# Transformer layer: attention over strided-convolution keys, ternary feed-forward with low-rank term

A Trainium2 kernel in raw Bass, and a series of changes to it. Each change is traced through the code, then its result is given.

The kernel records every instruction and every semaphore wait in one Python pass into five engine queues, and a block then issues each queue on its engine. Slices of 1024 tokens are layer-normalised, transposed into `xnT`, convolved with stride 2 into `xd` and projected to keys and values; `split` writes keys and queries as three bf16 parts, which go through DRAM into the 96 product rows of `keys` and `queries`. Score maxima are computed ahead of use and enter the score matmul through rows 96 to 98, so scalar can take the exponential straight from PSUM while tensor accumulates values and row sums. `chunk_tail` then applies the output projection, the second layer norm and the squared-ReLU feed-forward, whose ternary weights are built during the attention steps. Each instruction that is given a counter returns a (semaphore, count) mark, and buffers are reused behind waits that cover their last readers.

## The inputs

The reference program's inputs, by name, type and shape:

~~~text
L0_attn_x: float32 [1, 4096, 256]
L0_attn_q_w: float32 [256, 256]
L0_attn_q_b: float32 [256]
L0_attn_k_w: float32 [256, 256]
L0_attn_k_b: float32 [256]
L0_attn_v_w: float32 [256, 256]
L0_attn_v_b: float32 [256]
L0_attn_conv_w: float32 [256, 1, 3]
L0_attn_conv_b: float32 [256]
L0_attn_out_w: float32 [256, 256]
L0_attn_out_b: float32 [256]
L0_ffn_fast_b: float32 [16, 16]
L0_ffn_w_fc: float32 [1024, 256]
L0_ffn_w_proj: float32 [256, 1024]
L0_ffn_u: float32 [1024, 16]
L0_ffn_v: float32 [16, 256]
L0_ffn_gate: float32 []
~~~

## The kernel

This version passes the check below.

~~~python
import struct
from contextlib import ExitStack
import concourse.bass as bass
from concourse import mybir
F32 = mybir.dt.float32
BF16 = mybir.dt.bfloat16
ALU = mybir.AluOpType
ACT = mybir.ActivationFunctionType
AX_X = mybir.AxisListType.X
P = 128
BANK = 512
LN_EPS = 1e-5
SCALE_MIN = 1e-5
PARTS = 3
Q_PART = (0, 0, 0, 1, 1, 2)
K_PART = (0, 1, 2, 0, 1, 0)
MINUS_ONES = struct.unpack("<f", struct.pack("<I", 0xBF80BF80))[0]
def build_layer(nc, x, q_wT, q_b, k_wT, k_b, v_wT, v_b, conv_w, conv_b, o_wT, o_b,
                fast_bT, w_fc, w_proj, uT, v_lr, gate, ident_f, out):
    N, C = x.shape
    NK = N // 2
    D = 16
    H = C // D
    KC = C // P
    F = w_fc.shape[0]
    FT = F // P
    R = uT.shape[0]
    G = 4
    NG = H // G
    CH = BANK
    NCH = N // CH
    QT = CH // P
    NB = NCH * NG
    KT = NK // P
    SPLIT = len(Q_PART) * D
    ROWS = SPLIT + PARTS
    VW = D + 1
    SC = 1024
    NSC = N // SC
    SK = SC // 2
    ST = SC // P
    LEAD = 4
    SLOTS = 4
    RING = 2 * G
    SCALE = float(D) ** -0.5
    with ExitStack() as ctx:
        queue = {name: [] for name in ("tensor", "vector", "scalar", "gpsimd", "sync")}
        def counter(name):
            return {"sem": ctx.enter_context(nc.semaphore(name)), "count": 0}
        def do(engine, issue, sig=None, by=1):
            queue[engine].append((issue, sig, by))
            if sig is None:
                return None
            sig["count"] += by
            return sig["sem"], sig["count"]
        def wait(engine, *marks):
            for mark in marks:
                if mark is not None:
                    queue[engine].append((lambda e, m=mark: e.wait_ge(m[0], m[1]), None, 0))
        def issue_all(name, e):
            for issue, sig, by in queue[name]:
                ins = issue(e)
                if sig is not None:
                    ins.then_inc(sig["sem"], by)
        def sb(name, shape, dt=F32):
            return ctx.enter_context(nc.sbuf_tensor(name, shape, dt))
        keys = sb("keys", [ROWS, H, NK], BF16)
        queries = sb("queries", [ROWS, SLOTS, G, CH], BF16)
        xnT = sb("xnT", [P, KC, 1 + N])
        values = sb("values", [P, KT, H, VW])
        ring = sb("ring", [P, RING * CH])
        probs = [ring[:, i * CH:(i + 1) * CH] for i in range(RING)]
        qw = sb("qw", [P, KC, C])
        ow = sb("ow", [P, KC, C])
        w1 = sb("w1", [P, KC, F])
        kw, vw = w1[:, 0, 0:KC * C].rearrange("p (k c) -> p k c", k=KC), \
            w1[:, 1, 0:KC * C].rearrange("p (k c) -> p k c", k=KC)
        w2_all = sb("w2_all", [P, FT * C])
        w2 = w2_all[:, :].rearrange("p (f c) -> p f c", f=FT)
        full = sb("full", [P, CH])
        rest = sb("rest", [P, CH])
        part = sb("part", [P, PARTS, CH], BF16)
        r2 = sb("r2", [P, FT * C])
        xd = r2[:, 0:KC * SK].rearrange("p (k n) -> p k n", k=KC)
        oT = sb("oT", [P, CH])
        attn_all = sb("attn_all", [P, 2 * QT * C])
        attn = attn_all[:, 0:QT * C].rearrange("p (t c) -> p t c", t=QT)
        attnT = attn_all[:, QT * C:2 * QT * C].rearrange("p (k n) -> p k n", k=KC)
        x1 = sb("x1", [P, QT, C])
        xs = [b.rearrange("p (t c) -> p t c", t=ST) for b in
              (ring[:, 0:ST * C], ring[:, ST * C:2 * ST * C], w2_all[:, :], attn_all[:, :])]
        relu = sb("relu", [P, BANK])
        mrows = sb("mrows", [P, CH], BF16)
        ow_parts = ow[:, :, :].bitcast(BF16)
        split_sets = ((full[:, :], rest[:, :], [part[:, j, :] for j in range(PARTS)]),
                      (oT[:, :], relu[:, :], [mrows[:, :], ow_parts[:, 0, :], ow_parts[:, 1, :]]))
        maxes = sb("maxes", [P, 2, QT, G, 2])
        maxs = sb("maxs", [P, QT, G])
        maxr = sb("maxr", [P, QT, G])
        mparts = sb("mparts", [P, QT, P], BF16)
        rden = sb("rden", [P, QT, G])
        stats = sb("stats", [P, ST, 6])
        meanvar = sb("meanvar", [P, ST, 2])
        rstd = sb("rstd", [P, ST])
        shift = sb("shift", [P, ST])
        half = sb("half", [P, ST])
        ident = sb("ident", [P, P])
        identb = sb("identb", [P, P], BF16)
        vb_all = sb("vb_all", [P, C])
        ob_all = sb("ob_all", [P, C])
        qb = sb("qb", [P, KC])
        qbs = sb("qbs", [P, KC])
        kb = sb("kb", [P, KC])
        cw = sb("cw", [P, KC, 3])
        cb = sb("cb", [P, KC])
        fbT = sb("fbT", [R, R])
        vlr = sb("vlr", [R, C])
        uTs = x1[0:R, :, :].rearrange("r t c -> r (t c)")
        gcol = sb("gcol", [R, 1])
        low = sb("low", [R, C])
        wstat = sb("wstat", [P, 4])
        psum = [ctx.enter_context(nc.psum_tensor(f"bank{i}", [P, BANK], F32)) for i in range(4, 8)]
        wide = [ctx.enter_context(nc.psum_tensor(f"wide{i}", [P, 2 * BANK], F32)) for i in range(2)]
        score_bank = psum[0:2]
        pv_bank, misc_bank = psum[2], psum[3]
        k_parts = nc.dram_tensor("k_parts", [PARTS, C, NK], BF16).ap()
        q_parts = nc.dram_tensor("q_parts", [2, PARTS, P, CH], BF16).ap()
        s_const = counter("s_const")
        s_const2 = counter("s_const2")
        s_x = [counter(f"s_x{i}") for i in range(NSC)]
        s_kout = [counter(f"s_kout{i}") for i in range(2 * NSC)]
        s_kin = [counter(f"s_kin{i}") for i in range(NSC)]
        s_qout = [counter(f"s_qout{i}") for i in range(2)]
        s_qin = [counter(f"s_qin{i}") for i in range(2)]
        s_ow = counter("s_ow")
        s_mrows = counter("s_mrows")
        s_xload = counter("s_xload")
        s_store = counter("s_store")
        s_w = [counter(f"s_w{i}") for i in range(2)]
        s_pool = counter("s_pool")
        s_dve = counter("s_dve")
        s_act = counter("s_act")
        s_pe = counter("s_pe")
        s_max_scores = counter("s_max_scores")
        s_max = counter("s_max")
        s_scores = counter("s_scores")
        s_exp = counter("s_exp")
        s_pv = counter("s_pv")
        def pe(issue, sig=s_pe):
            return do("tensor", issue, sig)
        def matmul(o, lhsT, rhs, start=True, stop=True, sig=None):
            return do("tensor", lambda e: e.matmul(o, lhsT, rhs, start=start, stop=stop), sig)
        def transpose(o, i, eye, sig=None):
            return do("tensor", lambda e: e.transpose(o, i, eye), sig)
        def dve(issue, sig=s_dve):
            return do("vector", issue, sig)
        def act(o, i, func, bias=0.0, scale=1.0, sig=s_act):
            if func is None:
                return do("scalar", lambda e: e.copy(o, i), sig)
            return do("scalar", lambda e: e.activation(o, i, func, bias=bias, scale=scale), sig)
        def pool(issue, sig=s_pool):
            return do("gpsimd", issue, sig)
        def dma(o, i, sig):
            return do("sync", lambda e: e.dma_start(o, i), sig, by=16)
        banks = [p[:, :] for p in psum]
        free = {}
        lent = {"banks": [0, 1, 3], "next": 0}
        def borrow():
            i = lent["banks"][lent["next"] % len(lent["banks"])]
            lent["next"] += 1
            wait("tensor", free.get(i))
            return i, banks[i]
        def give_back(i, reader):
            free[i] = reader
        def load_slice(s):
            return dma(xs[s], x[s * SC:(s + 1) * SC, :].rearrange("(t p) c -> p t c", p=P), s_x[s])
        def contraction(matrix):
            return matrix.rearrange("(k p) c -> p k c", p=P)
        x_loaded = {0: load_slice(0)}
        for dst, src in ((ident[:, :], ident_f), (cw[:, :, :], contraction(conv_w)), (cb[:, :], conv_b),
                         (kw, contraction(k_wT)), (kb[:, :], k_b),
                         (vw, contraction(v_wT)), (vb_all[:, :], v_b.rearrange("(a c) -> a c", a=1).broadcast_to([P, C])),
                         (qw[:, :, :], contraction(q_wT)), (qb[:, :], q_b)):
            consts = dma(dst, src, s_const)
        for s in range(1, NSC):
            x_loaded[s] = load_slice(s)
        for dst, src in ((ob_all[:, :], o_b.rearrange("(a c) -> a c", a=1).broadcast_to([P, C])),
                         (fbT[:, :], fast_bT), (vlr[:, :], v_lr), (uTs, uT),
                         (gcol[:, :], gate.rearrange("(a c) -> a c", a=1).broadcast_to([R, 1]))):
            late_consts = dma(dst, src, s_const2)
        pool(lambda e: e.memset(half[:, :], -0.5))
        pool(lambda e: e.memset(xnT[:, :, 0:1], 0.0))
        pool(lambda e: e.memset(mparts[:, :, :], 0.0))
        pool_consts = pool(lambda e: e.memset(values[:, :, :, D:VW], 1.0))
        pv_read = dve(lambda e: e.memset(pv_bank[:, :], 0.0))
        aggregated = [None]
        def layer_norm_stats(src, t0, tiles, ready, stats_read):
            at = slice(t0, t0 + tiles)
            wait("vector", ready, aggregated[0])
            for t in range(t0, t0 + tiles):
                mark = dve(lambda e, t=t: e.bn_stats(stats[:, t, :], src[:, t, :]))
            wait("vector", mark, stats_read)
            for t in range(t0, t0 + tiles):
                mark = dve(lambda e, t=t: e.bn_aggr(meanvar[:, t, :], stats[:, t, :]))
            aggregated[0] = mark
            wait("gpsimd", mark, pool_consts)
            mark = pool(lambda e: e.tensor_scalar(rstd[:, at], meanvar[:, at, 1], LN_EPS, None, ALU.add))
            wait("gpsimd", mark)
            mark = pool(lambda e: e.tensor_tensor(rstd[:, at], rstd[:, at], half[:, at], ALU.pow))
            wait("gpsimd", mark)
            mark = pool(lambda e: e.tensor_tensor(shift[:, at], meanvar[:, at, 0], rstd[:, at], ALU.mult))
            wait("gpsimd", mark)
            return pool(lambda e: e.tensor_scalar(shift[:, at], shift[:, at], -1.0, None, ALU.mult))
        def normalise(engine, sig, dst, src, t):
            return do(engine, lambda e: e.tensor_scalar(dst[:, t, :], src[:, t, :], rstd[:, t:t + 1],
                                                        shift[:, t:t + 1], ALU.mult, ALU.add), sig)
        split_read = [{"full": None, "parts": None} for _ in split_sets]
        def split(which, bank, ready, bias, scale, engine, sig, store, store_sig):
            i, b = bank
            whole_t, rest_t, parts = split_sets[which]
            read = split_read[which]
            wait("scalar", ready, read["full"])
            whole = act(whole_t, b, ACT.Identity, bias=bias, scale=scale)
            give_back(i, whole)
            wait(engine, whole, read["parts"])
            first = do(engine, lambda e: e.tensor_copy(parts[0], whole_t), sig)
            wait(engine, first)
            m = do(engine, lambda e: e.tensor_tensor(rest_t, whole_t, parts[0], ALU.subtract), sig)
            wait(engine, m)
            second = do(engine, lambda e: e.tensor_copy(parts[1], rest_t), sig)
            wait(engine, second)
            third = do(engine, lambda e: e.tensor_tensor(parts[2], rest_t, parts[1], ALU.subtract), sig)
            for j, mark in enumerate((first, second, third)):
                wait("sync", mark)
                stored = dma(store(j), parts[j], store_sig)
            read["full"], read["parts"] = third, stored
            return stored
        stats_read = None
        xs_read = [None] * NSC
        xd_read = None
        xnT_ready, k_ready = [], []
        def norm_slice(s):
            nonlocal stats_read
            xb = xs[s]
            mark = layer_norm_stats(xb, 0, ST, x_loaded[s], stats_read)
            wait("scalar", mark)
            for t in range(ST):
                stats_read = mark = act(xb[:, t, :], xb[:, t, :], ACT.Identity, bias=shift[:, t:t + 1],
                                        scale=rstd[:, t:t + 1])
                if t % QT == QT - 1:
                    wait("tensor", mark, consts)
                    for k in range(KC):
                        i, bank = borrow()
                        for j in range(QT):
                            m = transpose(bank[:, j * P:(j + 1) * P],
                                          xb[:, t - QT + 1 + j, k * P:(k + 1) * P], ident[:, :], s_pe)
                        wait("scalar", m)
                        at = 1 + s * SC + (t // QT) * BANK
                        got = act(xnT[:, k, at:at + BANK], bank, None)
                        give_back(i, got)
                    xs_read[s] = m
            xnT_ready.append(got)
        v_ready = None
        def keys_of_slice(s):
            wait("vector", xnT_ready[s], xd_read, consts, pool_consts)
            for k in range(KC):
                tap = [xnT[:, k, s * SC + i:s * SC + i + 2 * SK - 1:2] for i in range(3)]
                m = dve(lambda e, k=k, a=tap[1]: e.tensor_scalar(xd[:, k, :], a, cw[:, k, 1:2], cb[:, k:k + 1],
                                                                 ALU.mult, ALU.add))
                for i in (0, 2):
                    wait("vector", m)
                    m = dve(lambda e, k=k, i=i, a=tap[i]: e.scalar_tensor_tensor(
                        out=xd[:, k, :], in0=a, scalar=cw[:, k, i:i + 1], in1=xd[:, k, :],
                        op0=ALU.mult, op1=ALU.add))
            wait("tensor", m)
            for c in range(KC):
                bank = borrow()
                for k in range(KC):
                    m = matmul(bank[1], kw[:, k, c * P:(c + 1) * P], xd[:, k, :], start=(k == 0),
                               stop=(k == KC - 1), sig=s_pe)
                engine, sig = (("vector", s_dve), ("gpsimd", s_pool))[c]
                stored = split(c, bank, m, kb[:, c:c + 1], 1.0, engine, sig,
                               lambda j, c=c: k_parts[j, c * P:(c + 1) * P, s * SK:(s + 1) * SK], s_kout[2 * s + c])
                wait("sync", stored)
                hs = c * (H // KC)
                for i, j in enumerate(K_PART):
                    m = dma(keys[i * D:(i + 1) * D, hs:hs + H // KC, s * SK:(s + 1) * SK],
                            k_parts[j, c * P:(c + 1) * P, s * SK:(s + 1) * SK].rearrange("(h d) n -> d h n", d=D),
                            s_kin[s])
            k_ready.append(m)
        def values_of_slice(s):
            nonlocal xd_read, v_ready
            for pair in range(SK // P // 2):
                i, bank = borrow()
                for j in range(2):
                    o, kt = bank[:, j * C:(j + 1) * C], pair * 2 + j
                    for k in range(KC):
                        m = matmul(o, xd[:, k, kt * P:(kt + 1) * P], vw[:, k, :], start=(k == 0),
                                   stop=(k == KC - 1), sig=s_pe)
                xd_read = m
                wait("vector", m)
                kt = s * (SK // P) + pair * 2
                v_ready = dve(lambda e, kt=kt, bank=bank: e.tensor_tensor(
                    values[:, kt:kt + 2, :, 0:D], bank.rearrange("p (t h d) -> p t h d", t=2, h=H),
                    vb_all[:, :].rearrange("p (h d) -> p h d", d=D).unsqueeze(1).broadcast_to([P, 2, H, D]), ALU.add))
                give_back(i, v_ready)
        q_ready = {}
        q_stored = {}
        scores_mark = {}
        q_rows_ready = {}
        unit = {"n": 0, "max": []}
        tile = {"n": 0, "exp": []}
        quad_done = []
        oT_read = attn_read = relu_read = mrows_read = None
        def queries_of(pair):
            c, hc, par, slot = pair // KC, pair % KC, pair % 2, (2 * pair) % SLOTS
            bank = borrow()
            wait("tensor", xnT_ready[c * CH // SC])
            for k in range(KC):
                m = matmul(bank[1], qw[:, k, hc * P:(hc + 1) * P], xnT[:, k, 1 + c * CH:1 + (c + 1) * CH],
                           start=(k == 0), stop=(k == KC - 1), sig=s_pe)
            wait("sync", q_ready.get(pair - 2))
            wait("scalar", qbs_ready)
            stored = split(0, bank, m, qbs[:, hc:hc + 1], SCALE, "gpsimd", s_pool,
                           lambda j: q_parts[par, j, :, :], s_qout[par])
            wait("sync", stored, scores_mark.get(2 * pair - SLOTS + 1))
            for i, j in enumerate(Q_PART):
                m = dma(queries[i * D:(i + 1) * D, slot:slot + 2, :, :].rearrange("d b g n -> d (b g) n"),
                        q_parts[par, j, :, :].rearrange("(h d) n -> d h n", d=D), s_qin[par])
            q_ready[pair] = m
        def max_scores(b, q, g, h, j):
            n, head = unit["n"], b % NG * G + g
            bank = wide[n % 2]
            if j == 0:
                wait("tensor", q_ready[b // 2])
                if n >= 2:
                    wait("tensor", unit["max"][n - 2])
                if b == 0:
                    wait("tensor", *k_ready[NSC // 2 * h:NSC // 2 * (h + 1)])
            at = h * (NK // 2) + j * BANK
            m = matmul(bank[:, j * BANK:(j + 1) * BANK], queries[0:SPLIT, b % SLOTS, g, q * P:(q + 1) * P],
                       keys[0:SPLIT, head, at:at + BANK], sig=s_max_scores if j else None)
            if j == 1:
                unit["n"] += 1
                wait("vector", m)
                unit["max"].append(dve(lambda e: e.tensor_reduce(maxes[:, b % 2, q, g, h:h + 1], bank[:, :],
                                                                 AX_X, ALU.max), s_max))
        oT_ready = attn_ready = None
        def max_units(b):
            if b == 0:
                return [(b, q, g, h, j) for h in range(2) for q in range(QT) for g in range(G) for j in range(2)]
            return [(b, q, g, h, j) for q in range(QT) for g in range(G) for h in range(2) for j in range(2)]
        mparts_read = None
        def split_max(b):
            cols = mparts[:, :, :].rearrange("p t (g w) -> p t g w", g=G)
            mx = maxes[:, b % 2, :, :, :]
            wait("vector", unit["max"][-1], mparts_read, pool_consts)
            m = dve(lambda e: e.tensor_tensor(maxs[:, :, :], mx[:, :, :, 0], mx[:, :, :, 1], ALU.max))
            left = maxs
            for j in range(PARTS):
                wait("vector", m)
                m = dve(lambda e, j=j, a=left: e.tensor_copy(cols[:, :, :, j], a[:, :, :]))
                if j < PARTS - 1:
                    wait("vector", m)
                    m = dve(lambda e, j=j, a=left: e.tensor_tensor(maxr[:, :, :], a[:, :, :], cols[:, :, :, j],
                                                                   ALU.subtract))
                    left = maxr
            return m
        def place_max(b, ready):
            nonlocal mparts_read
            i, bank = borrow()
            turned = bank[:, 0:BANK // 2].bitcast(BF16)
            wait("tensor", ready, identb_ready)
            for q in range(QT):
                m = transpose(turned[:, q * P:(q + 1) * P], mparts[:, q, :], identb[:, :], s_pe)
            mparts_read = m
            wait("scalar", m, q_rows_ready.get(b - 1, mrows_read))
            m = act(mrows[:, :], turned, None)
            give_back(i, m)
            wait("sync", m, scores_mark.get(b - SLOTS))
            for g in range(G):
                m = dma(queries[SPLIT:ROWS, b % SLOTS, g, :], mrows[32 * g:32 * g + PARTS, :], s_mrows)
            q_rows_ready[b] = m
        def score_tile(b, kt, g):
            n, head = tile["n"], b % NG * G + g
            tile["n"] += 1
            bank = score_bank[n % 2]
            if kt == 0 and g == 0:
                wait("tensor", q_rows_ready[b], minus_ones, free.get(0), free.get(1))
            if n >= 2:
                wait("tensor", tile["exp"][n - 2])
            m = matmul(bank[:, :], keys[0:ROWS, head, kt * P:(kt + 1) * P], queries[0:ROWS, b % SLOTS, g, :],
                       sig=s_scores)
            scores_mark[b] = m
            wait("scalar", m)
            if n < RING:
                wait("scalar", xs_read[n * CH // (ST * C)])
            else:
                wait("scalar", quad_done[n // G - 2])
            tile["exp"].append(act(probs[n % RING], bank[:, :], ACT.Exp, sig=s_exp))
        def times_v(step):
            nonlocal pv_read
            b, kt = step // KT, step % KT
            wait("tensor", tile["exp"][G * step + G - 1], v_ready)
            if kt == 0:
                wait("tensor", pv_read)
            for g in range(G):
                m = matmul(pv_bank[32 * g:32 * g + VW, :], values[:, kt, b % NG * G + g, :],
                           probs[(G * step + g) % RING], start=(kt == 0), stop=(kt == KT - 1),
                           sig=s_pv if g == G - 1 else None)
            quad_done.append(m)
        def copy_sums():
            nonlocal pv_read, oT_ready
            wait("scalar", quad_done[-1], oT_read)
            oT_ready = pv_read = act(oT[:, :], pv_bank[:, :], None)
        def divide_sums(b):
            nonlocal oT_read, attn_ready
            i, bank = borrow()
            wait("tensor", oT_ready)
            for q in range(QT):
                m = transpose(bank[:, q * P:(q + 1) * P], oT[:, q * P:(q + 1) * P], ident[:, :], s_pe)
            oT_read = m
            sums = bank.rearrange("p (t g w) -> p t g w", t=QT, g=G)
            wait("vector", m, attn_read)
            m = dve(lambda e: e.reciprocal(rden[:, :, :], sums[:, :, :, D]))
            wait("vector", m)
            at = b % NG * G * D
            attn_ready = dve(lambda e: e.tensor_tensor(
                attn[:, :, at:at + G * D].rearrange("p t (g d) -> p t g d", g=G), sums[:, :, :, 0:D],
                rden[:, :, :].unsqueeze(3).broadcast_to([P, QT, G, D]), ALU.mult))
            give_back(i, attn_ready)
        w_ready = {}
        def ternary(w, t1, t2, ready):
            wait("gpsimd", ready)
            for issue in (lambda e: e.tensor_scalar(t1, w, wstat[:, 1:2], None, ALU.is_gt),
                          lambda e: e.tensor_scalar(t2, w, wstat[:, 2:3], None, ALU.is_lt),
                          lambda e: e.tensor_tensor(t1, t1, t2, ALU.subtract),
                          lambda e: e.tensor_tensor(t1, t1, w, ALU.subtract),
                          lambda e: e.tensor_tensor(w, w, t1, ALU.add),
                          lambda e: e.tensor_scalar(w, w, wstat[:, 0:1], None, ALU.mult)):
                m = pool(issue)
                wait("gpsimd", m)
            return m
        def scales(w, width, ready):
            wait("vector", ready, wstat_read[0])
            m = dve(lambda e: e.tensor_reduce(wstat[:, 3:4], w, AX_X, ALU.add, apply_absolute_value=True))
            wait("vector", m)
            m = dve(lambda e: e.tensor_scalar(wstat[:, 0:1], wstat[:, 3:4], 1.0 / width, SCALE_MIN,
                                              ALU.mult, ALU.max))
            wait("vector", m)
            dve(lambda e: e.tensor_scalar(wstat[:, 1:2], wstat[:, 0:1], 0.5, None, ALU.mult))
            return dve(lambda e: e.tensor_scalar(wstat[:, 2:3], wstat[:, 0:1], -0.5, None, ALU.mult))
        wstat_read = [None]
        def ffn_weights():
            i, bank = borrow()
            wait("tensor", late_consts)
            m = matmul(bank[0:R, 0:C], fbT[:, :], vlr[:, :], sig=s_pe)
            wait("vector", m, late_consts)
            low_ready = dve(lambda e: e.tensor_scalar(low[:, :], bank[0:R, 0:C], gcol[:, 0:1], None, ALU.mult))
            give_back(i, low_ready)
            yield
            tmp = [None, None]
            def hidden_rows(f):
                base = f % 2 * 3 * C
                w, t1, t2 = (r2[:, base + i * C:base + (i + 1) * C] for i in range(3))
                wait("sync", xd_read, tmp[f % 2])
                m = dma(w, w_fc[f * P:(f + 1) * P, :], s_w[f % 2])
                wstat_read[0] = ternary(w, t1, t2, scales(w, C, m))
                return w, wstat_read[0]
            following = hidden_rows(0)
            yield
            for f in range(FT):
                (w, m), following = following, hidden_rows(f + 1) if f + 1 < FT else None
                i, bank = borrow()
                wait("tensor", m, low_ready)
                for k in range(KC):
                    o = bank[:, k * P:(k + 1) * P]
                    matmul(o, w[:, k * P:(k + 1) * P], ident[:, :], start=True, stop=False)
                    m = matmul(o, low[:, k * P:(k + 1) * P], uTs[:, f * P:(f + 1) * P], start=False, stop=True,
                               sig=s_pe)
                tmp[f % 2] = m
                wait("scalar", m, xd_read)
                w_ready[1] = act(w1[:, :, f * P:(f + 1) * P],
                                 bank[:, 0:C].rearrange("p (k n) -> p k n", k=KC), None)
                give_back(i, w_ready[1])
                yield
            wide_w = r2[:, 0:F]
            for c in range(KC):
                wait("sync", tmp[0], tmp[1])
                ready = dma(wide_w, w_proj[c * P:(c + 1) * P, :], s_w[c % 2])
                ready = scales(wide_w, F, ready)
                for h in range(2):
                    w = wide_w[:, h * BANK:(h + 1) * BANK]
                    m = ternary(w, r2[:, F:F + BANK], r2[:, F + BANK:F + 2 * BANK], ready)
                    yield
                    yield
                    yield
                    i, bank = borrow()
                    wait("tensor", m)
                    for j in range(4):
                        m2 = transpose(bank[:, j * P:(j + 1) * P], w[:, j * P:(j + 1) * P], ident[:, :], s_pe)
                    wait("scalar", m2)
                    w_ready[2] = act(w2[:, 4 * h:4 * h + 4, c * P:(c + 1) * P],
                                     bank.rearrange("p (j n) -> p j n", j=4), None)
                    give_back(i, w_ready[2])
                wstat_read[0] = m
                tmp = [m2, m2]
                yield
            r2_read[0] = m2
        r2_read = [None]
        state = {"stored": None, "attnT": None, "relu": None}
        def chunk_tail(c):
            nonlocal attn_read, stats_read, relu_read
            last = c == NCH - 1
            HT = QT // 2
            HN = HT * P
            elementwise, ew_sig = ("vector", s_dve) if last else ("gpsimd", s_pool)
            x2 = (ring if last else r2)[:, 0:QT * C].rearrange("p (t c) -> p t c", t=QT)
            hidden = [r2[:, :], ring[:, FT * HN:2 * FT * HN] if last else r2[:, :]]
            rows = out[c * CH:(c + 1) * CH, :].rearrange("(t p) c -> p t c", p=P)
            wait("sync", state["stored"] if c else w_ready[1])
            m = dma(x1[:, :, :], x[c * CH:(c + 1) * CH, :].rearrange("(t p) c -> p t c", p=P), s_xload)
            wait("gpsimd", m, late_consts)
            x1_ready = pool(lambda e: e.tensor_tensor(
                x1[:, :, :], x1[:, :, :], ob_all[:, :].unsqueeze(1).broadcast_to([P, QT, C]), ALU.add))
            def turn(src, ready, h):
                i, bank = borrow()
                wait("tensor", ready)
                for k in range(KC):
                    for q in range(HT):
                        at = k * HN + q * P
                        m = transpose(bank[:, at:at + P], src[:, h * HT + q, k * P:(k + 1) * P], ident[:, :], s_pe)
                wait("scalar", m, state["attnT"])
                got = act(attnT[:, :, h * HN:(h + 1) * HN], bank.rearrange("p (k n) -> p k n", k=KC), None)
                give_back(i, got)
                return m, got
            turned = [None, None]
            normed = [None, None]
            for h in range(2):
                attn_read, turned[h] = turn(attn, attn_ready, h)
                yield
            for h in range(2):
                i, bank = borrow()
                wait("tensor", turned[h], ow_ready)
                for j in range(HT):
                    q = HT * h + j
                    for k in range(KC):
                        m = matmul(bank[:, j * C:(j + 1) * C], attnT[:, k, q * P:(q + 1) * P], ow[:, k, :],
                                   start=(k == 0), stop=(k == KC - 1), sig=s_pe)
                state["attnT"] = m
                tiles = x1[:, HT * h:HT * (h + 1), :]
                wait("vector", m, x1_ready)
                m = dve(lambda e, tiles=tiles, bank=bank: e.tensor_tensor(
                    tiles, bank.rearrange("p (t c) -> p t c", t=HT), tiles, ALU.add))
                give_back(i, m)
                ready = layer_norm_stats(x1, HT * h, HT, m, stats_read)
                wait(elementwise, ready, r2_read[0], quad_done[-1] if last else None)
                for q in range(HT * h, HT * (h + 1)):
                    normed[h] = normalise(elementwise, ew_sig, x2, x1, q)
                stats_read = normed[h]
                yield
            yield
            for h in range(2):
                _, turned[h] = turn(x2, normed[h], h)
                yield
            hidden_ready = [None, None]
            def widen(h):
                nonlocal relu_read
                for fp in range(FT // 2):
                    i, bank = borrow()
                    wait("tensor", turned[h], w_ready[1])
                    for j in range(2):
                        f = 2 * fp + j
                        for k in range(KC):
                            m = matmul(bank[:, j * HN:(j + 1) * HN], w1[:, k, f * P:(f + 1) * P],
                                       attnT[:, k, h * HN:(h + 1) * HN], start=(k == 0), stop=(k == KC - 1),
                                       sig=s_pe)
                    state["attnT"] = m
                    wait("scalar", m, relu_read)
                    m = act(relu[:, :], bank, ACT.Relu)
                    give_back(i, m)
                    wait(elementwise, m, r2_read[0])
                    dst = hidden[h][:, fp * BANK:(fp + 1) * BANK]
                    relu_read = hidden_ready[h] = do(
                        elementwise, lambda e, dst=dst: e.tensor_tensor(dst, relu[:, :], relu[:, :], ALU.mult), ew_sig)
                    yield
            def narrow(h):
                i, bank = borrow()
                wait("tensor", hidden_ready[h], w_ready[2])
                for j in range(HT):
                    for f in range(FT):
                        at = f * HN + j * P
                        m = matmul(bank[:, j * C:(j + 1) * C], hidden[h][:, at:at + P], w2[:, f, :],
                                   start=(f == 0), stop=(f == FT - 1), sig=s_pe)
                r2_read[0] = m
                tiles = x1[:, HT * h:HT * (h + 1), :]
                wait("vector", m)
                m = dve(lambda e, tiles=tiles, bank=bank: e.tensor_tensor(
                    tiles, bank.rearrange("p (t c) -> p t c", t=HT), tiles, ALU.add))
                give_back(i, m)
                wait("sync", m)
                state["stored"] = dma(rows[:, HT * h:HT * (h + 1), :], tiles, s_store)
            if last:
                yield from widen(0)
                yield from widen(1)
                narrow(0)
                narrow(1)
            else:
                for h in range(2):
                    yield from widen(h)
                    narrow(h)
                    yield
        units = [u for b in range(NB) for u in max_units(b)]
        per_step = len(max_units(0)) // KT
        norm_slice(0)
        wait("vector", consts)
        identb_ready = dve(lambda e: e.tensor_copy(identb[:, :], ident[:, :]))
        qbs_ready = dve(lambda e: e.tensor_scalar(qbs[:, :], qb[:, :], SCALE, None, ALU.mult))
        early = 0
        for s in range(NSC):
            if s + 1 < NSC:
                norm_slice(s + 1)
            keys_of_slice(s)
            if s == 0:
                queries_of(0)
            values_of_slice(s)
            if s in (1, 2):
                for u in units[early:early + per_step * KT // 4]:
                    max_scores(*u)
                early += per_step * KT // 4
        wait("gpsimd", *[read["full"] for read in split_read])
        minus_ones = pool(lambda e: e.memset(keys[SPLIT:ROWS, :, :].bitcast(F32), MINUS_ONES))
        wait("gpsimd", minus_ones)
        lent["banks"], lent["next"] = [3], 0
        wait("sync", split_read[1]["full"], split_read[1]["parts"])
        ow_ready = dma(ow[:, :, :], contraction(o_wT), s_ow)
        oT_read, relu_read, mrows_read = (split_read[1]["full"],) * 2 + (split_read[1]["parts"],)
        taken = per_step * KT
        for u in units[early:taken]:
            max_scores(*u)
        parts0 = split_max(0)
        place_max(0, parts0)
        stage = ffn_weights()
        for step in range(NB * KT + 1):
            b, kt = step // KT, step % KT
            if b < NB:
                target = min(per_step * (step + 1 + KT + LEAD),
                             per_step * KT + -(-per_step * KT * (step + 1) // (KT - LEAD)))
                later = units[taken:target]
                taken = target
                score_tile(b, kt, 0)
                score_tile(b, kt, 1)
                for u in later[:3]:
                    max_scores(*u)
                score_tile(b, kt, 2)
                for u in later[3:]:
                    max_scores(*u)
                score_tile(b, kt, 3)
                if kt == KT - LEAD - 1 and b + 1 < NB:
                    parts = split_max(b + 1)
                if kt == KT - LEAD + 1 and b + 1 < NB:
                    place_max(b + 1, parts)
                if kt == 1 and b % 2 == 0 and b + 2 < NB:
                    queries_of(b // 2 + 1)
                if kt == 2 and b > 0:
                    divide_sums(b - 1)
                if kt in (3, 5, 7, 9, 11, 15):
                    if kt == 3 and b % NG == 0 and b > 0:
                        for _ in stage:
                            pass
                        stage = chunk_tail(b // NG - 1)
                    next(stage, None)
            if step > 0:
                times_v(step - 1)
                if step % KT == 0:
                    copy_sums()
        banks += [w[:, j * BANK:(j + 1) * BANK] for w in wide for j in range(2)]
        lent["banks"], lent["next"] = [3, 0, 1, 4, 5, 6, 7], 0
        free.update({0: tile["exp"][-2], 1: tile["exp"][-1]})
        free.update({i: unit["max"][-1] for i in range(4, 8)})
        divide_sums(NB - 1)
        for _ in chunk_tail(NCH - 1):
            pass
        for s in s_kout + s_qout + [s_store]:
            wait("sync", (s["sem"], s["count"]))
        with nc.Block() as block:
            @block.tensor
            def _(e):
                issue_all("tensor", e)
            @block.vector
            def _(e):
                issue_all("vector", e)
            @block.scalar
            def _(e):
                issue_all("scalar", e)
            @block.gpsimd
            def _(e):
                issue_all("gpsimd", e)
            @block.sync
            def _(e):
                issue_all("sync", e)
def kernel(**inputs):
    import numpy as np
    import concourse.bacc as bacc
    from concourse.bass_utils import run_bass_kernel_spmd
    def get(name):
        return np.asarray(inputs[name])
    def by_partition(name):
        return get(name).reshape(-1, P).T
    x = get("L0_attn_x")
    arrays = {
        "x": x.reshape(x.shape[1:]),
        "q_wT": get("L0_attn_q_w").T, "q_b": by_partition("L0_attn_q_b"),
        "k_wT": get("L0_attn_k_w").T, "k_b": by_partition("L0_attn_k_b"),
        "v_wT": get("L0_attn_v_w").T, "v_b": get("L0_attn_v_b"),
        "conv_w": get("L0_attn_conv_w").reshape(x.shape[2], -1), "conv_b": by_partition("L0_attn_conv_b"),
        "o_wT": get("L0_attn_out_w").T, "o_b": get("L0_attn_out_b"),
        "fast_bT": get("L0_ffn_fast_b").T,
        "w_fc": get("L0_ffn_w_fc"), "w_proj": get("L0_ffn_w_proj"),
        "uT": get("L0_ffn_u").T, "v_lr": get("L0_ffn_v"), "gate": get("L0_ffn_gate").reshape(1),
        "ident_f": np.eye(P, dtype=np.float32),
    }
    arrays = {name: np.ascontiguousarray(a) for name, a in arrays.items()}
    nc = bacc.Bacc("TRN2", target_bir_lowering=False, num_devices=1)
    args = [nc.dram_tensor(name, a.shape, mybir.dt.from_np(a.dtype), kind="ExternalInput").ap()
            for name, a in arrays.items()]
    out = nc.dram_tensor("out", arrays["x"].shape, F32, kind="ExternalOutput").ap()
    build_layer(nc, *args, out)
    result = run_bass_kernel_spmd(nc, [arrays], core_ids=[0])
    return result.results[0]["out"].reshape(x.shape)
~~~

## The check

Each version is built for the chip and then run in the instruction-level simulator with its race detector on. The run must end, and the outputs must be finite and agree with the reference within bounds. A version can fail by a data race (a PSUM bank conflict among them), a semaphore race, a deadlock, NaN or inf, wrong values, a read of memory that it has not written, or a refusal by the build. The simulator fills memory that was never written with NaN and refuses most reads of bytes that still belong to an earlier tile.

## Change 1, to the kernel above

This one passes the check and is taken as given; a later change starts from it.

~~~diff
--- before.py
+++ after.py
@@ -132,6 +132,7 @@
         s_kin = [counter(f"s_kin{i}") for i in range(NSC)]
         s_qout = [counter(f"s_qout{i}") for i in range(2)]
         s_qin = [counter(f"s_qin{i}") for i in range(2)]
+        s_minus = counter("s_minus")
         s_ow = counter("s_ow")
         s_mrows = counter("s_mrows")
         s_xload = counter("s_xload")
@@ -192,6 +193,12 @@
         pool(lambda e: e.memset(xnT[:, :, 0:1], 0.0))
         pool(lambda e: e.memset(mparts[:, :, :], 0.0))
         pool_consts = pool(lambda e: e.memset(values[:, :, :, D:VW], 1.0))
+        wait("gpsimd", pool_consts)
+        m = pool(lambda e: e.memset(keys[SPLIT:ROWS, 0, :].bitcast(F32), MINUS_ONES))
+        wait("gpsimd", m)
+        wait("sync", m)
+        minus_ones = dma(keys[SPLIT:ROWS, 1:H, :], keys[SPLIT:ROWS, 0:1, :].broadcast_to([PARTS, H - 1, NK]),
+                         s_minus)
         pv_read = dve(lambda e: e.memset(pv_bank[:, :], 0.0))
         aggregated = [None]
         def layer_norm_stats(src, t0, tiles, ready, stats_read):
@@ -199,11 +206,11 @@
             wait("vector", ready, aggregated[0])
             for t in range(t0, t0 + tiles):
                 mark = dve(lambda e, t=t: e.bn_stats(stats[:, t, :], src[:, t, :]))
-            wait("vector", mark, stats_read)
+            wait("vector", mark, *stats_read)
             for t in range(t0, t0 + tiles):
                 mark = dve(lambda e, t=t: e.bn_aggr(meanvar[:, t, :], stats[:, t, :]))
             aggregated[0] = mark
-            wait("gpsimd", mark, pool_consts)
+            wait("gpsimd", mark, pool_consts, *stats_read)
             mark = pool(lambda e: e.tensor_scalar(rstd[:, at], meanvar[:, at, 1], LN_EPS, None, ALU.add))
             wait("gpsimd", mark)
             mark = pool(lambda e: e.tensor_tensor(rstd[:, at], rstd[:, at], half[:, at], ALU.pow))
@@ -215,7 +222,10 @@
             return do(engine, lambda e: e.tensor_scalar(dst[:, t, :], src[:, t, :], rstd[:, t:t + 1],
                                                         shift[:, t:t + 1], ALU.mult, ALU.add), sig)
         split_read = [{"full": None, "parts": None} for _ in split_sets]
-        def split(which, bank, ready, bias, scale, engine, sig, store, store_sig):
+        def split(which, bank, ready, bias, scale, engine, sig, store, store_sig, copier=None):
+            copier, copier_sig = copier or (engine, sig)
+            def rounding(dst, src):
+                return (lambda e: e.copy(dst, src)) if copier == "scalar" else (lambda e: e.tensor_copy(dst, src))
             i, b = bank
             whole_t, rest_t, parts = split_sets[which]
             read = split_read[which]
@@ -235,7 +245,7 @@
                 stored = dma(store(j), parts[j], store_sig)
             read["full"], read["parts"] = third, stored
             return stored
-        stats_read = None
+        stats_read = ()
         xs_read = [None] * NSC
         xd_read = None
         xnT_ready, k_ready = [], []
@@ -244,9 +254,14 @@
             xb = xs[s]
             mark = layer_norm_stats(xb, 0, ST, x_loaded[s], stats_read)
             wait("scalar", mark)
+            wait("gpsimd", mark)
             for t in range(ST):
-                stats_read = mark = act(xb[:, t, :], xb[:, t, :], ACT.Identity, bias=shift[:, t:t + 1],
-                                        scale=rstd[:, t:t + 1])
+                if t % 2:
+                    mark = act(xb[:, t, :], xb[:, t, :], ACT.Identity, bias=shift[:, t:t + 1],
+                                            scale=rstd[:, t:t + 1])
+                else:
+                    even = normalise("gpsimd", s_pool, xb, xb, t)
+                    wait("tensor", even)
                 if t % QT == QT - 1:
                     wait("tensor", mark, consts)
                     for k in range(KC):
@@ -259,6 +274,7 @@
                         got = act(xnT[:, k, at:at + BANK], bank, None)
                         give_back(i, got)
                     xs_read[s] = m
+            stats_read = (mark, even)
             xnT_ready.append(got)
         v_ready = None
         def keys_of_slice(s):
@@ -280,7 +296,8 @@
                                stop=(k == KC - 1), sig=s_pe)
                 engine, sig = (("vector", s_dve), ("gpsimd", s_pool))[c]
                 stored = split(c, bank, m, kb[:, c:c + 1], 1.0, engine, sig,
-                               lambda j, c=c: k_parts[j, c * P:(c + 1) * P, s * SK:(s + 1) * SK], s_kout[2 * s + c])
+                               lambda j, c=c: k_parts[j, c * P:(c + 1) * P, s * SK:(s + 1) * SK], s_kout[2 * s + c],
+                               copier=("scalar", s_act) if c else None)
                 wait("sync", stored)
                 hs = c * (H // KC)
                 for i, j in enumerate(K_PART):
@@ -557,7 +574,7 @@
                 wait(elementwise, ready, r2_read[0], quad_done[-1] if last else None)
                 for q in range(HT * h, HT * (h + 1)):
                     normed[h] = normalise(elementwise, ew_sig, x2, x1, q)
-                stats_read = normed[h]
+                stats_read = (normed[h],)
                 yield
             yield
             for h in range(2):
@@ -617,20 +634,26 @@
         identb_ready = dve(lambda e: e.tensor_copy(identb[:, :], ident[:, :]))
         qbs_ready = dve(lambda e: e.tensor_scalar(qbs[:, :], qb[:, :], SCALE, None, ALU.mult))
         early = 0
-        for s in range(NSC):
-            if s + 1 < NSC:
-                norm_slice(s + 1)
-            keys_of_slice(s)
-            if s == 0:
-                queries_of(0)
-            values_of_slice(s)
-            if s in (1, 2):
-                for u in units[early:early + per_step * KT // 4]:
-                    max_scores(*u)
-                early += per_step * KT // 4
-        wait("gpsimd", *[read["full"] for read in split_read])
-        minus_ones = pool(lambda e: e.memset(keys[SPLIT:ROWS, :, :].bitcast(F32), MINUS_ONES))
-        wait("gpsimd", minus_ones)
+        early = 0
+        def early_maxima(share):
+            nonlocal early
+            for u in units[early:early + share]:
+                max_scores(*u)
+            early += share
+        norm_slice(1)
+        keys_of_slice(0)
+        queries_of(0)
+        norm_slice(2)
+        values_of_slice(0)
+        keys_of_slice(1)
+        norm_slice(3)
+        values_of_slice(1)
+        keys_of_slice(2)
+        early_maxima(per_step * KT // 4)
+        values_of_slice(2)
+        keys_of_slice(3)
+        early_maxima(per_step * KT // 4)
+        values_of_slice(3)
         lent["banks"], lent["next"] = [3], 0
         wait("sync", split_read[1]["full"], split_read[1]["parts"])
         ow_ready = dma(ow[:, :, :], contraction(o_wT), s_ow)
~~~

## Change 2, on top of change 1

This one passes the check and is taken as given; later changes start from it.

~~~diff
--- before.py
+++ after.py
@@ -232,12 +232,12 @@
             wait("scalar", ready, read["full"])
             whole = act(whole_t, b, ACT.Identity, bias=bias, scale=scale)
             give_back(i, whole)
-            wait(engine, whole, read["parts"])
-            first = do(engine, lambda e: e.tensor_copy(parts[0], whole_t), sig)
+            wait(copier, whole, read["parts"])
+            first = do(copier, rounding(parts[0], whole_t), copier_sig)
             wait(engine, first)
             m = do(engine, lambda e: e.tensor_tensor(rest_t, whole_t, parts[0], ALU.subtract), sig)
-            wait(engine, m)
-            second = do(engine, lambda e: e.tensor_copy(parts[1], rest_t), sig)
+            wait(copier, m)
+            second = do(copier, rounding(parts[1], rest_t), copier_sig)
             wait(engine, second)
             third = do(engine, lambda e: e.tensor_tensor(parts[2], rest_t, parts[1], ALU.subtract), sig)
             for j, mark in enumerate((first, second, third)):
@@ -296,8 +296,7 @@
                                stop=(k == KC - 1), sig=s_pe)
                 engine, sig = (("vector", s_dve), ("gpsimd", s_pool))[c]
                 stored = split(c, bank, m, kb[:, c:c + 1], 1.0, engine, sig,
-                               lambda j, c=c: k_parts[j, c * P:(c + 1) * P, s * SK:(s + 1) * SK], s_kout[2 * s + c],
-                               copier=("scalar", s_act) if c else None)
+                               lambda j, c=c: k_parts[j, c * P:(c + 1) * P, s * SK:(s + 1) * SK], s_kout[2 * s + c])
                 wait("sync", stored)
                 hs = c * (H // KC)
                 for i, j in enumerate(K_PART):
~~~

## Change 3, on top of change 2

~~~diff
--- before.py
+++ after.py
@@ -274,7 +274,6 @@
                         got = act(xnT[:, k, at:at + BANK], bank, None)
                         give_back(i, got)
                     xs_read[s] = m
-            stats_read = (mark, even)
             xnT_ready.append(got)
         v_ready = None
         def keys_of_slice(s):
@@ -296,7 +295,8 @@
                                stop=(k == KC - 1), sig=s_pe)
                 engine, sig = (("vector", s_dve), ("gpsimd", s_pool))[c]
                 stored = split(c, bank, m, kb[:, c:c + 1], 1.0, engine, sig,
-                               lambda j, c=c: k_parts[j, c * P:(c + 1) * P, s * SK:(s + 1) * SK], s_kout[2 * s + c])
+                               lambda j, c=c: k_parts[j, c * P:(c + 1) * P, s * SK:(s + 1) * SK], s_kout[2 * s + c],
+                               copier=("scalar", s_act) if c else None)
                 wait("sync", stored)
                 hs = c * (H // KC)
                 for i, j in enumerate(K_PART):
~~~

The change removes the assignment of `stats_read` at the end of `norm_slice` and has the scalar engine issue the rounding copies for the second half of the keys. Two things are to be checked: whether the scalar copies in `split` are ordered with gpsimd's subtractions, and whether `meanvar`, `rstd` and `shift` are overwritten only after the previous slice's readers have finished.

In `split`, scalar issues `first` after `whole` and `read["parts"]`; gpsimd subtracts after `wait(engine, first)`, scalar copies after `wait(copier, m)`, and gpsimd subtracts again after `wait(engine, second)`. The copies and subtractions are ordered.

In `norm_slice` nothing assigns `stats_read` any more, so it is still `()` when slice 1 is normalised; `chunk_tail` sets it only much later. `wait("vector", mark, *stats_read)` thus holds only vector's own `s_dve` mark. Up to that point vector has waited on the x loads, `consts` and `s_dve`, never on `s_pool` or `s_act`.

Slice 0's eighth `bn_aggr` raises `s_dve` to 17 and releases gpsimd to read `meanvar[:, at, 1]` and then `meanvar[:, at, 0]`. Vector goes on through `identb`, `qbs` and eight `bn_stats` of slice 1, and its `bn_aggr` rewrites `meanvar[:, 0, :]` with nothing ordering it after those reads: a data race on `meanvar`. gpsimd's rewrite of `rstd` likewise no longer waits for scalar's reads, but it stands behind slice 1's last `bn_aggr`, so `meanvar` is met first.

Verdict: it fails with a data race.

Result: the version failed with a data race.

~~~text
RaceCondition: Single-core race (core 0)
WRITE(meanvar) without proper synchronization with prior op READ(meanvar) which is Pool instruction #11, but this WRITE is only synchronized with Pool instructions through #4.
Prior Instruction I-23317 :  PL TensorScalarPtr wait:S[s_pool]>=4 out=[dt.float32@rstd_set:[[8, 128], [1, 8]]] in=[dt.float32@meanvar_set+1:[[16, 128], [2, 8]], 0.00001] op0=AluOpType.add reverse0=False op1=AluOpType.bypass reverse1=False apply_transpose=False is_tensor_scalar_addr=False is_scalar_tensor_tensor=False is_tensor_tensor_scan=False negate_second_output=False  update:S[s_pool]++1
Current Instruction I-13367 : DVE BNStatsAggregate wait:S[s_dve]>=27 out=[dt.float32@meanvar_set:[[16, 128], [1, 2]]] in=[dt.float32@stats_set:[[48, 128], [1, 6]]]  update:S[s_dve]++1
  Fil
~~~

## Change 4, on top of change 2

~~~diff
--- before.py
+++ after.py
@@ -296,7 +296,8 @@
                                stop=(k == KC - 1), sig=s_pe)
                 engine, sig = (("vector", s_dve), ("gpsimd", s_pool))[c]
                 stored = split(c, bank, m, kb[:, c:c + 1], 1.0, engine, sig,
-                               lambda j, c=c: k_parts[j, c * P:(c + 1) * P, s * SK:(s + 1) * SK], s_kout[2 * s + c])
+                               lambda j, c=c: k_parts[j, c * P:(c + 1) * P, s * SK:(s + 1) * SK], s_kout[2 * s + c],
+                               copier=("scalar", s_act) if c else None)
                 wait("sync", stored)
                 hs = c * (H // KC)
                 for i, j in enumerate(K_PART):
~~~

The change passes the scalar engine and `s_act` as `copier` for the second half of the keys, leaving the subtractions on gpsimd. Two things are to be checked: whether gpsimd's writes of `parts[2]` are ordered after the previous stores though only scalar waits on `read["parts"]`, and whether `read["full"]` covers the last reads of `whole_t` and `rest_t` on both engines.

For `c` = 1, set 1 has `mrows` and the two halves of `ow_parts` as `parts`. Scalar executes `wait(copier, whole, read["parts"])`, then the copy `first`. `read["parts"]` stands for 48 on the previous slice's own `s_kout` counter, three stores of 16, so the wait needs all three to finish. gpsimd starts with `wait(engine, first)`, an `s_act` count reached only after scalar passed that wait. `third`, which writes `parts[2]`, is behind it and also behind `wait(engine, second)`. The write follows the previous stores through `first`.

`whole_t` is read by `first` on scalar and by `m` on gpsimd; `rest_t` is read by `second` on scalar and `third` on gpsimd. The chain is `wait(engine, first)`, then `wait(copier, m)`, then `wait(engine, second)`, then `third`. When `third` finishes, all four reads are over. `read["full"]` is that `third`, and `wait("scalar", ready, read["full"])` stands before the next `whole`; the next `rest_t` write waits for the `first` after it. Both buffers are rewritten only after their last reads on either engine.

Verdict: it passes the check.

Result: the version passed the check.

## Change 5, on top of change 2

~~~diff
--- before.py
+++ after.py
@@ -210,7 +210,7 @@
             for t in range(t0, t0 + tiles):
                 mark = dve(lambda e, t=t: e.bn_aggr(meanvar[:, t, :], stats[:, t, :]))
             aggregated[0] = mark
-            wait("gpsimd", mark, pool_consts, *stats_read)
+            wait("gpsimd", mark, pool_consts)
             mark = pool(lambda e: e.tensor_scalar(rstd[:, at], meanvar[:, at, 1], LN_EPS, None, ALU.add))
             wait("gpsimd", mark)
             mark = pool(lambda e: e.tensor_tensor(rstd[:, at], rstd[:, at], half[:, at], ALU.pow))
@@ -296,7 +296,8 @@
                                stop=(k == KC - 1), sig=s_pe)
                 engine, sig = (("vector", s_dve), ("gpsimd", s_pool))[c]
                 stored = split(c, bank, m, kb[:, c:c + 1], 1.0, engine, sig,
-                               lambda j, c=c: k_parts[j, c * P:(c + 1) * P, s * SK:(s + 1) * SK], s_kout[2 * s + c])
+                               lambda j, c=c: k_parts[j, c * P:(c + 1) * P, s * SK:(s + 1) * SK], s_kout[2 * s + c],
+                               copier=("scalar", s_act) if c else None)
                 wait("sync", stored)
                 hs = c * (H // KC)
                 for i, j in enumerate(K_PART):
~~~

The change removes `stats_read` from gpsimd's wait in `layer_norm_stats` and has the scalar engine issue the rounding copies for the second half of the keys. Two things are to be checked: whether gpsimd overwrites `rstd` and `shift` only after the previous slice's readers have finished, and whether the scalar copies and gpsimd subtractions in `split` wait for each other's results.

In `layer_norm_stats` vector still executes `wait("vector", mark, *stats_read)` before the first `bn_aggr`. In `norm_slice` that tuple is tile 7's `s_act` mark and tile 6's `s_pool` mark; the Trainium skill's page "TensorE: Matmul & The Clock Gate" gives FIFO order for ACT, DVE and each GPSIMD core, so the two marks cover scalar's four and gpsimd's four readers of `rstd` and `shift`. gpsimd then waits for `mark`, the `s_dve` count of the last `bn_aggr`, which vector issues only after both marks were reached. The shorter gpsimd wait therefore carries the same order through vector. In `chunk_tail` vector waits in the same line for slice 3's tuple at first and then for the preceding half's `normed[h]`, so that holds there too.

In `split` with `c` = 1, scalar's `first` waits for `whole` and `read["parts"]`. gpsimd's first subtraction waits for `first`, scalar's `second` waits for `m`, and gpsimd's `third` waits for `second`. Each handover between `s_act` and `s_pool` has its own wait, and the next `whole` waits for `third` as `read["full"]`. Every result is complete before it is read.

Verdict: it passes the check.

Result: the version passed the check.
